# A change to a kernel

A Trainium2 kernel in raw Bass. Each change is traced through the code before it is run; then its result is given, and at the end why.

## The inputs

From the reference program:

~~~python
kernel_name = 'mk_hybrid_d1_jaxref_r8_3c020f'
~~~

The reference program's inputs, by name, type and shape:

~~~text
L0_attn_a_hidden_states: float32 [4, 512, 128]
L0_attn_a_rms1_w: float32 [128]
L0_attn_a_rms2_w: float32 [128]
L0_attn_a_in_proj_w: float32 [128, 512]
L0_attn_a_conv_w: float32 [256, 1, 4]
L0_attn_a_conv_b: float32 [256]
L0_attn_a_x_proj_w: float32 [256, 96]
L0_attn_a_dt_proj_w: float32 [64, 256]
L0_attn_a_dt_proj_b: float32 [256]
L0_attn_a_A_log: float32 [256, 16]
L0_attn_a_D_skip: float32 [256]
L0_attn_a_out_proj_w: float32 [256, 128]
L0_attn_a_router_w: float32 [128, 8]
L0_attn_a_Wg: float32 [8, 128, 512]
L0_attn_a_Wu: float32 [8, 128, 512]
L0_attn_a_Wd: float32 [8, 512, 128]
L0_attn_b_W_dq: float32 [64, 128]
L0_attn_b_W_uq: float32 [128, 64]
L0_attn_b_W_dkv: float32 [64, 128]
L0_attn_b_W_uk: float32 [128, 64]
L0_attn_b_W_uv: float32 [128, 64]
L0_attn_b_W_o: float32 [128, 128]
L0_ffn_w_gate: int32 [384, 128]
L0_ffn_w_up: int32 [384, 128]
L0_ffn_w_down: int32 [128, 384]
~~~

## The kernel

This version passes the check below. Parts that the changes do not touch are left out, as marked.

~~~python
from contextlib import ExitStack
import concourse.bass as bass
from concourse import mybir
F32 = mybir.dt.float32
BF16 = mybir.dt.bfloat16
F32R = mybir.dt.float32r
I32 = mybir.dt.int32
U32 = mybir.dt.uint32
ALU = mybir.AluOpType
ACT = mybir.ActivationFunctionType
AX = mybir.AxisListType.X
P = 128
EPS = 1e-5
NEG = -1.0e38
class Chain:
    def __init__(self, eng, sem):
        self.eng, self.sem, self.n = eng, sem, 0
    def link(self, ins):
        self.n += 1
        ins.then_inc(self.sem, 1)
        self.eng.wait_ge(self.sem, self.n)
def build(nc, x_in, rms1_w, rms2_w, in_proj_w, conv_w, conv_b, x_proj_w, dt_proj_w, dt_proj_b,
          A_log, D_skip, out_proj_w, router_w, Wg, Wu, Wd, W_dq, W_uq, W_dkv, W_uk, W_uv, W_o,
          w_gate, w_up, w_down, out):
    NB, L, D = x_in.shape
    NT = NB * L // P
    TB = L // P
    DI = in_proj_w.shape[1] // 2
    CT = DI // P
    NS = A_log.shape[1]
# ... lines 31 to 39 left out
    HB = 2
    HL = HB * L
# ... lines 42 to 47 left out
    with ctx:
# ... lines 49 to 53 left out
        def bank(k, n=1):
            return ps[:, k, :] if n == 1 else ps[:, k:k + n, :]
# ... lines 56 to 60 left out
        nbr = sb("nb", [P, 2, TB, NROW])
        nb = nbr[:, :, :, 0:D]
# ... lines 63 to 67 left out
        small = sb("small", [P, 4, NT])
# ... lines 69 to 72 left out
        neghalf = sb("neghalf", [P, NT])
# ... lines 74 to 98 left out
        arena = sb("arena", [P, ARENA])
# ... lines 100 to 120 left out
        dtb = carve([CT])
# ... lines 122 to 132 left out
        xc = carve([CT, HL])
        zs = carve([CT, HL])
        delta = carve([CT, HL])
# ... lines 136 to 261 left out
        s_var = sem("variance_ready")
        s_rstd = sem("rstd_ready")
# ... lines 264 to 266 left out
        s_ip = sem("in_proj_done")
        s_xi = sem("xi_ready")
        s_zs = sem("z_ready")
        s_dtr = sem("dt_product_read")
        s_cv = sem("conv_done")
        s_cd = sem("conv_on_dve_done")
        s_cc = sem("conv_on_dve_step")
        s_xc = sem("xc_ready")
# ... lines 275 to 284 left out
        s_dl = sem("delta_ready")
        s_dx = sem("dx_ready")
# ... lines 287 to 295 left out
        s_ys = sem("y_summed")
        s_yg = sem("y_gated")
        s_op = sem("out_proj_done")
        s_r = sem("residual_ready")
# ... lines 300 to 378 left out
        def tiles_of(h):
            return slice(2 * TB * h, 2 * TB * h + 2 * TB)
        DT = (2, 4, 4, 4)
        X_BANK = (4, 0, 4, 4)
        OUT_BANK = (4, 5, 6, 7)
        def state_of(b, n):
            return b * NS + n
        ON_POOL, POOL_LAG, SUM_LAG = ((1, 3, 6, 8, 11, 13), (1, 3, 6, 8, 11, 13), (1, 3, 6, 8, 11, 13), (1, 6)), 2, 2
        NST = NB * NS
        on_pool = [g for g in range(NST) if g % NS in ON_POOL[g // NS]]
# ... lines 389 to 410 left out
        loads += [(dst[:, e:e + 1], src[e * P:e * P + P].rearrange("(p o) -> p o", o=1))
                  for e in range(CT) for dst, src in ((convb, conv_b), (dtb, dt_proj_b), (dsk, D_skip))]
        loads.append((xpw[:, :, :], x_proj_w.rearrange("(e p) n -> p e n", p=P)))
        def turn(rows, cols=P):
            turn.n += 1
            k = [turn.n - 1 - g.start for g in PREPS if g.start < turn.n <= g.stop][0]
            return ps[0:rows, 4, k * P:k * P + cols]
# ... lines 418 to 420 left out
        for src, dst in ((0, wgT), (1, wuT), (2, None)):
            for t in range(HT):
                cs = slice(t * P, t * P + P)
                prep.append((turn(P), wflt[:, src, cs], ident[:], True,
                             wdT[:, t, :] if dst is None else dst[:, cs], 0))
        n0 = len(prep)
        prep += [(turn(QL), auq[:, 0:QL], ident[:], True, auqT[0:QL, :], 0),
                 (turn(P), ao[:, :], ident[:], True, aoT[:, :], 0),
                 (turn(P), adq[0:QL, :], auqT[0:QL, :], False, wqq[:], n0 + 1),
                 (turn(P), auqT[0:QL, :], adq[0:QL, :], False, aqqT[:, :], n0 + 1),
                 (turn(KVL), auv[:, 0:KVL], aoT[:, :], False, av[0:KVL, :], n0 + 2),
                 (turn(KVL), auk[:, 0:KVL], aqqT[:, :], False, akT[0:KVL, :], n0 + 4),
# ... lines 433 to 454 stand in the diff
        turns = (((0, 0, 0), (0, 2, P)), ((1, 0, 0), (1, 2, P)), ((0, 1, 0), (1, 1, 2 * P)), ((0, 3, 0),), ((1, 3, 0),))
        TURNS = len(turns)
        PAIRS, UNITS, LAG = NH // 2, (NH // 4) * TB, 2
        HP = PAIRS // 2
        uses = {"qk": "qk_rest", "o_turn": "o_add", "f_turn": "f_low"}
        PATTERN = (("maxima", 0, "use", "maxima", 1, "values", "maxima", "short"),
                   (0, "use", "maxima", 1, "maxima", "short"))
# ... lines 462 to 466 left out
        for a in range(NB * PAIRS + HP + LAG):
# ... lines 468 to 472 left out
            for i in range(2):
                c = 2 * (a - HP - LAG) + i
                unit = 0 <= c < NB * UNITS
                for part in PATTERN[i]:
# ... lines 477 to 480 left out
                    elif part in (0, 1):
                        if unit:
                            steps.append(("scores", c, part))
                    elif part == "values":
# ... lines 485 to 491 left out
                    elif part == "use":
                        steps += use
                        use = []
                    elif later:
# ... lines 496 to 507 left out
        last = NB - 1
        in_moe = {0: [("h2norm",)], 2: [("h2turn", 1)], 3: [("route",)], 4: [("top_a",)], 5: [("top_b",)],
                  6: [("rank",)], 7: [("slots",)], 8: [("add_r", 0)], 9: [("add_r", 1)], 10: [("add_r", 2)],
                  11: [("add_r", 3)],
                  1: [("h2turn", 0), ("targets", 0)], 22: [("targets", 1)],
# ... lines 513 to 526 left out
        before = [("o_turn", last, 0), ("o_turn", last, 1)] + left
# ... lines 528 to 542 left out
        def _(sp):
            for b in range(NB):
                sp.dma_start(x[:, tiles(b), :], xd[b]).then_inc(s_x[b], 16)
            sp.wait_ge(s_w, 16 * len(loads))
# ... lines 547 to 552 left out
            ):
                sp.dma_start(dst, src).then_inc(s_aw, 16)
            sp.dma_start(wde[:, :, :].rearrange("p e (t d) -> p e t d", t=FT),
                         Wd.rearrange("e (t p) d -> p e t d", p=P)).then_inc(s_wg, 16)
            sp.wait_ge(s_zr, 1)
            for h in range(2):
                sp.dma_start(moe_rows[h].rearrange("(p q) d -> p q d", p=P),
# ... lines 560 to 567 stand in the diff
                sp.dma_start(wgu[:, k, w, :], (Wg, Wu)[w][k]).then_inc(s_wg, 16)
            def spread_b(g):
                b, n = divmod(g, NS)
                wait(sp, s_dbx, g - BS + 1)
                sp.dma_start(bs[:, g % BS, :], bc_rows[b, n:n + 1, :].to_broadcast([P, L])).then_inc(s_bs[g % BS], 16)
            def spread_c(g):
                b, n = divmod(g, NS)
                if g - CS in on_pool:
                    sp.wait_ge(s_hp, pool_count(g - CS))
                else:
                    wait(sp, s_cp, dve_count(g - CS))
                sp.dma_start(cs_rows[:, g % CS, :], bc_rows[b, NS + n:NS + n + 1, :].to_broadcast([P, L])
                             ).then_inc(s_cs[g % CS], 16)
            def store_rows(b):
                sp.wait_ge(s_dts, b + 1)
                sp.dma_start(bc_rows[b], dts[RK:RK + 2 * NS, b % HB, :]).then_inc(s_bt, 16)
            STORE_AT = {0: 0, BS: 1, 28: 2, first_1 + 2: 3}
            for g in range(NST):
                if g in STORE_AT:
                    store_rows(STORE_AT[g])
                if g % NS == 0:
                    sp.wait_ge(s_bt, 16 * (g // NS + 1))
# ... lines 590 to 592 left out
                m = g - NS * HB - 4
# ... lines 594 to 597 left out
            def load_blocks(h):
                sp.wait_ge(s_sc[h], 16 * 2 * TH)
                if h == 0:
                    sp.wait_ge(s_dx, NB)
                    sp.wait_ge(s_ys, NST - NS + 1)
                for q in range(len(CH) - 1):
                    if h == 0 and q == EARLY:
                        sp.wait_ge(s_op, NB)
                    sp.dma_start(xg[h][:, CH[q]:CH[q + 1], :],
                                 moe_rows[h][CH[q] * P:CH[q + 1] * P, :].rearrange("(b p) d -> p b d", p=P)
                                 ).then_inc(s_xg[h][q], 16)
            def load_outputs(b):
                h, c = divmod(b, HB)
                for k in range(YR):
                    sp.wait_ge(s_yst[k], 16 * len([i for i in range(NBLK * (h + 1)) if i % YR == k]))
                sp.dma_start(got[b], moe_out[h][2 * c * L:2 * (c + 1) * L, :].rearrange(
# ... lines 614 to 616 left out
            def place_ones(b):
                sp.wait_ge(s_rows, 1)
                sp.wait_ge(s_kz, b + 1)
                for r in range(2):
                    sp.dma_start(kz[64 * r + QR:64 * r + QR + 24:8, kslot(b), r, :, :],
                                 onesr[0:3, :].unsqueeze(1).to_broadcast([3, PAIRS, L])).then_inc(s_ones[b], 16)
            def place_zeros(b):
                if b == 2:
                    sp.wait_ge(s_fu, tile_number(0, NB - 1, HT - 1) + 1)
                for r in range(2):
                    sp.dma_start(qq[64 * r + QR:64 * r + 64:8, b % SL, :, :],
                                 zeror[0:8, :].unsqueeze(1).to_broadcast([8, PAIRS, L])
                                 ).then_inc(s_qz[b], 16)
            def place(b, w, parts):
                g = kslot(b) if w else b % SL
                for n, part in enumerate(((0, 0, 1, 0, 2, 1, 1), (0, 1, 0, 2, 0, 1, 2))[w]):
                    if part in parts and w == 0:
                        sp.dma_start(qq[n:P:8, g, :, :], qp[:, w, part, :]).then_inc(s_qk[b][w], 16)
                    elif part in parts:
                        for r in range(2):
                            sp.dma_start(kz[64 * r + n:64 * r + 64:8, g, r, :, :],
                                         qp[64 * r:64 * r + 64, w, part, :]).then_inc(s_qk[b][w], 16)
            def place_first(b, w):
                if b >= SL:
                    sp.wait_ge(s_s2, 2 * UNITS * (b - SL + 1))
# ... lines 642 to 645 left out
                sp.wait_ge(s_qh, 2 * b + w + 1)
                place(b, w, (0,))
            def place_rest(b, w):
                sp.wait_ge(s_qp, 2 * (2 * b + w) + 2)
# ... lines 650 to 660 left out
            for b in range(NB):
                sp.wait_ge(s_fa, NB + b + 1)
                sp.dma_start(od[b], x[:, tiles(b), :]).then_inc(s_out, 16)
            sp.wait_ge(s_out, 16 * NB)
        @block.gpsimd
        def _(pool):
            G = nc.gpsimd
            ch = Chain(pool, s_pch)
            G.memset(ident[:], 0.0)
            G.memset(cmask[:], 0.0)
            G.memset(kmask[:], 0.0)
            ch.link(G.memset(neghalf[:], -0.5))
            G.affine_select(out=ident[:], in_=ident[:], compare_op=ALU.not_equal, fill=1.0, base=0,
                            pattern=[[-1, P]], channel_multiplier=1).then_inc(s_const, 1)
            G.affine_select(out=cmask[:, L - P:L], in_=cmask[:, L - P:L], compare_op=ALU.is_ge, fill=NEG,
                            base=0, pattern=[[-1, P]], channel_multiplier=1)
            G.affine_select(out=kmask[:], in_=kmask[:], compare_op=ALU.is_ge, fill=NEG,
                            base=0, pattern=[[1, P]], channel_multiplier=-1)
            G.iota(iota8[:], pattern=[[1, NE]], base=0, channel_multiplier=0,
                   allow_small_or_imprecise_dtypes=True)
            G.memset(onesq[:, :], 1.0)
            ch.link(G.memset(tri[:, :], 1.0))
            G.affine_select(out=tri[:, :], in_=tri[:, :], compare_op=ALU.is_gt, fill=0.0, base=0,
                            pattern=[[1, P]], channel_multiplier=-1)
            G.memset(mk[:, TH, :], 0.0)
            G.memset(ones8[:, :], 1.0)
            G.iota(iota_b[:, :], pattern=[[1, NBLK]], base=0, channel_multiplier=0,
                   allow_small_or_imprecise_dtypes=True)
            ch.link(G.iota(iota_p[:, :], pattern=[[P, NE]], base=0, channel_multiplier=0,
                           allow_small_or_imprecise_dtypes=True))
            pool.sem_inc(s_const, 1)
            for c in range(HB):
                for j in range(TB):
                    G.iota(nbr[:, c, j, D:D + 1], pattern=[[0, 1]], base=2 * P * (TB * c + j), channel_multiplier=2,
                           allow_small_or_imprecise_dtypes=True)
            ch.link(G.memset(blank.rearrange("p q d -> p (q d)"), 0.0))
            G.iota(blank[:, :, D], pattern=[[2, NBLK]], base=2 * NTOK, channel_multiplier=2 * NBLK,
                   allow_small_or_imprecise_dtypes=True).then_inc(s_zr, 1)
            asked = [0]
            def powers(col, width):
                asked[0] += 1
                pool.wait_ge(s_var, asked[0])
                G.tensor_tensor(small[:, 2, col:col + width], small[:, 1, col:col + width],
                                neghalf[:, col:col + width], ALU.pow).then_inc(s_rstd, 1)
            def two_powers(h):
                asked[0] += 1
                pool.wait_ge(s_var, asked[0])
# ... lines 708 to 713 stand in the diff
            G.tensor_copy(wflt[:, :, :], wint[:, :, :]).then_inc(s_wflt, 1)
            def scatter(h, t, k):
                pool.wait_ge(s_sl, h + 1)
                pool.wait_ge(s_zf, 32)
                G.indirect_dma_start(moe_rows[h], bass.IndirectOffsetOnAxis(ap=slotu[:, h, k, t:t + 1], axis=0),
                                     nbr[:, t // TB, t % TB, :], None).then_inc(s_sc[h], 16)
            def put_block(i):
# ... lines 721 to 723 left out
                G.indirect_dma_start(moe_out[h], bass.IndirectOffsetOnAxis(ap=target[:, h, k:k + 1], axis=0),
                                     yb[:, i % YR, :], None).then_inc(s_yst[i % YR], 16)
            def form_dx(b):
                cs = slice(b % HB * L, b % HB * L + L)
                pool.wait_ge(s_dl, b + 1)
                G.tensor_tensor(dx[:, :, cs], delta[:, :, cs], xc[:, :, cs], ALU.mult).then_inc(s_dx, 1)
            DX_AT = {NS - 4: 1, 2 * NS - 1: 2, 3 * NS - 4: 3}
            for b in range(NB):
                cs = slice(b % HB * L, b % HB * L + L)
                pool.wait_ge(s_dx, b + 1)
                for n in range(NS):
# ... lines 735 to 739 left out
                    G.tensor_tensor(dBx[:, g % RING, :, :], dx[:, :, cs],
                                    bs[:, g % BS, :].unsqueeze(1).to_broadcast([P, CT, L]),
                                    ALU.mult).then_inc(s_dbx, 1)
                    p = g - POOL_LAG
                    if p in on_pool:
                        pool.wait_ge(s_cs[p % CS], 16 * (p // CS + 1))
                        pool.wait_ge(s_scan, CT * p + CT)
                        k = sums.index(p)
                        wait(pool, s_ys, k - SUMS + 1)
                        G.tensor_tensor(hC[:, slot(p), :, :], hst[:, p % STATES, :, :],
                                        cs_rows[:, p % CS, :].unsqueeze(1).to_broadcast([P, CT, L]),
                                        ALU.mult).then_inc(s_hp, 1)
# ... lines 752 to 758 stand in the diff
            for j in range(NST - SCATTER_FROM, 2 * TH):
                scatter(0, j // 2, j % 2)
            powers(2 * TB, 2 * TB)
            def clear_keys(b):
                G.memset(kz[:, kslot(b), :, :, :].rearrange("p r j l -> p (r j l)").bitcast(F32), 0.0).then_inc(s_kz, 1)
            def clear_values(b):
                v1 = vv[:, b].rearrange("p t h w -> p (t h) w")
                ch.link(G.memset(v1, 0.0))
                G.memset(v1[:, :, HS:HS + 1], 1.0).then_inc(s_vpad, 1)
            pool.wait_ge(s_op, NB)
            G.memset(onesr[:, :], 1.0)
            G.memset(zeror[:, :], 0.0).then_inc(s_rows, 1)
            def norm(b):
                powers(TB * b, TB)
            def add_output(b, qt):
                pool.wait_ge(s_yn, b * TB + qt + 1)
                G.tensor_tensor(x[:, TB * b + qt, :], x[:, TB * b + qt, :], yn[:, qt, :], ALU.add).then_inc(s_ya, 1)
            def split_qk(b, w):
# ... lines 777 to 780 left out
                G.tensor_copy(qp[:, w, 1, :], qr[:, w, :]).then_inc(s_qp, 1)
                pool.wait_ge(s_qp, 2 * n + 1)
                G.tensor_tensor(qp[:, w, 2, :], qr[:, w, :], qp[:, w, 1, :], ALU.subtract).then_inc(s_qp, 1)
            def split_max(b, q):
# ... lines 785 to 790 left out
                ch.link(G.tensor_copy(first, src))
                ch.link(G.tensor_tensor(rest, src, first, ALU.subtract))
                ch.link(G.tensor_copy(second, rest))
                G.tensor_tensor(third, rest, second, ALU.subtract).then_inc(s_m3, 1)
# ... lines 795 to 814 left out
        def _(act):
            S = nc.scalar
            ch = Chain(act, s_ach)
# ... lines 818 to 839 left out
            def logits(h):
                act.wait_ge(s_rt, h + 1)
                S.copy(wtok[:, tiles_of(h), :],
                       ps[:, (4, 7)[h], 0:2 * TB * NE].rearrange("p (t e) -> p t e", e=NE)).then_inc(s_rx, 1)
            def router_exp(h):
                act.wait_ge(s_rs2, h + 1)
                S.activation(wtok[:, tiles_of(h), :], wtok[:, tiles_of(h), :], ACT.Exp).then_inc(s_re, 1)
            def norm_h2(c):
                act.wait_ge(s_rstd, 3)
                for j in range(TB):
# ... lines 850 to 862 stand in the diff
                ch.link(S.activation(u[:, c, :, :], u[:, c, :, :], ACT.Exp, scale=-1.0))
            def soft_log(c):
                S.activation(u[:, c, :, :], u[:, c, :, :], ACT.Ln, bias=1.0).then_inc(s_u, 1)
            def second_softplus(n):
                if n == 0:
                    row_copy(1)
                    relu_abs(1, 0)
                elif n == 1:
                    relu_abs(1, 1)
                elif n == 2:
                    soft_exp(1)
                elif n == 3:
                    soft_log(1)
            def inputs_0():
                for c in range(HB):
                    banks = ((2, 3, 4, 5), (6, 7, 0, 1))[c]
                    for e in range(CT):
                        act.wait_ge(s_ip, 4 * c + e + 1)
                        S.copy(xip[:, c, e, 4:4 + L], bank(banks[e])).then_inc(s_xi, 1)
                    for e in range(CT):
                        act.wait_ge(s_ip, 4 * c + 2 + e + 1)
                        S.activation(zs[:, e, c * L:c * L + L], bank(banks[2 + e]), ACT.Silu).then_inc(s_zs, 1)
                for c in range(HB):
                    for e, (done, src) in enumerate(((s_cv, bank((2, 6)[c])), (s_cd, v[:, c, 1, :]))):
                        act.wait_ge(done, c + 1)
                        S.activation(xc[:, e, c * L:c * L + L], src, ACT.Silu,
                                     bias=convb[:, e:e + 1]).then_inc(s_xc, 1)
# ... lines 890 to 896 left out
                soft_exp(0)
                soft_log(0)
            def silu_conv(e, c, src):
                S.activation(xc[:, e, c * L:c * L + L], src, ACT.Silu, bias=convb[:, e:e + 1]).then_inc(s_xc, 1)
            def silu_z(e, c, src):
                S.activation(zr[:, e, c * L:c * L + L], src, ACT.Silu).then_inc(s_zs, 1)
            def silus_1():
# ... lines 904 to 920 stand in the diff
                copied[0] += 1
                act.wait_ge(s_ip, 4 * HB + copied[0])
            def copy_ahead(what, c, e):
                cs = slice(c * L, c * L + L)
                if what == "xi":
                    product_made()
                    S.copy(xip[:, c, e, 4:4 + L], bank(XI_BANK[c][e])).then_inc(s_xi, 1)
                elif what == "z":
                    product_made()
                    S.copy(zr[:, e, cs], bank(Z_BANK[c][e])).then_inc(s_xi, 1)
                elif what == "conv":
                    product_made()
                    act.wait_ge(s_dx, c + 1)
                    S.copy(xc[:, e, cs], bank(5)).then_inc(s_xi, 1)
                elif what == "silu":
                    silus_1()
                elif what == "rows":
                    row_copy(HB + c)
                elif what == "relu":
                    act.wait_ge(s_dtp, CT * (HB + c) + e + 1)
                    act.wait_ge(s_dl, HB + c)
                    last = S.activation(xT[:, e, :], bank(DT[HB + c] + e), ACT.Abs, bias=dtb[:, e:e + 1])
                    S.activation(zr[:, e, L:HL], bank(DT[HB + c] + e), ACT.Relu, bias=dtb[:, e:e + 1]).then_inc(s_dtr, 1)
                    if e == CT - 1:
                        ch.link(last)
                elif what == "exp":
                    ch.link(S.activation(xT[:, :, :], xT[:, :, :], ACT.Exp, scale=-1.0))
                elif what == "log":
                    S.activation(xT[:, :, :], xT[:, :, :], ACT.Ln, bias=1.0).then_inc(s_u, 1)
# ... lines 950 to 954 left out
            def decay(g, e):
                b, n = divmod(g, NS)
                c = b % HB
                wait(act, s_scan, CT * (g - 1) + e + 1)
                S.activation(bank(6 + e), delta[:, e, c * L:c * L + L], ACT.Exp,
                             scale=aneg[:, e, n:n + 1]).then_inc(s_da, 1)
            for g in range(NST):
                if g % NS == 0:
                    act.wait_ge(s_dl, g // NS + 1)
                decay(g, 0)
                decay(g, 1)
                if g in on_dve:
# ... lines 967 to 972 stand in the diff
                    prep_copies(PREP_AT.index(g - 2))
                if g in COPY_AT:
                    copy_ahead(*COPY_AT[g])
                if g == ROUTE_AT["input"]:
                    moe_input(0)
                    moe_input(1)
                if g == ROUTE_AT["logits"]:
                    logits(0)
                if g == ROUTE_AT["exp"]:
# ... lines 982 to 1033 left out
            parts = dict(f_turn=f_turn, turn=turn, qk=first_part, vals=vals, place_max=place_max, scores=exps, values=outputs,
                         h2turn=lambda c: moe_input(HB + c), route=lambda: logits(1), top_a=lambda: router_exp(1))
# ... lines 1036 to 1089 left out
        def _(dve):
            V = nc.vector
            ch = Chain(dve, s_dch)
            count = {"var": 0}
            def moments(src, b, n=TB):
# ... lines 1095 to 1100 left out
                ch.link(last)
            def power(n):
                count["var"] += 1
                n.then_inc(s_var, 1)
                dve.wait_ge(s_rstd, count["var"])
            def normalise(dst, src, t, rcol):
                return V.tensor_scalar(dst, src, mv[:, t, 0:1], rcol, ALU.subtract, ALU.mult)
            for c in range(HB):
                V.memset(xip[:, c, :, 0:4], 0.0)
            def norm_start(h):
                sl = tiles_of(h)
# ... lines 1112 to 1114 left out
                V.tensor_scalar(small[:, 0, sl], mv[:, sl, 1], EPS, None, ALU.add)
                count["var"] += 1
                V.tensor_scalar(small[:, 1, sl], mv[:, sl, 1], 1.0 + EPS, EPS * EPS, ALU.mult, ALU.add).then_inc(s_var, 1)
            def norm_rows(h):
                dve.wait_ge(s_rstd, h + 1)
                for c in range(HB):
# ... lines 1121 to 1123 left out
                    for j in range(TB):
                        t = TB * b + j
                        last = normalise(nb[:, c, j, :], x[:, t, :], t, small[:, 3, t:t + 1])
                    last.then_inc(s_nb, 1)
            def residual_rows(h):
                for t in range(2 * TB * h, 2 * TB * h + 2 * TB):
                    last = normalise(r[:, t, :], x[:, t, :], t, small[:, 2, t:t + 1])
                ch.link(last)
# ... lines 1132 to 1136 left out
            V.tensor_scalar(aneg[:, :, :], aneg[:, :, :], -1.0, None, ALU.mult)
            V.tensor_copy(identb[:], ident[:])
            for e in range(CT):
                if e == 0:
                    for k in range(DC):
                        V.tensor_scalar(convd[:, k, :], ident[:], convw[:, e, k:k + 1], None, ALU.mult)
                last = V.tensor_scalar(dskd[:, e, :], ident[:], dsk[:, e:e + 1], None, ALU.mult)
            last.then_inc(s_dconst, 1)
            def top_a(h):
                sl = tiles_of(h)
                dve.wait_ge(s_rx, h + 1)
                ch.link(V.tensor_reduce(m8[:, sl], wtok[:, sl, :], AX, ALU.max))
                V.tensor_tensor(wtok[:, sl, :], wtok[:, sl, :], m8[:, sl].unsqueeze(2).to_broadcast([P, TH, NE]),
                                ALU.subtract).then_inc(s_rs2, 1)
            def top_b(h):
                sl = tiles_of(h)
                dve.wait_ge(s_re, h + 1)
                wait(dve, s_rk, h)
                ch.link(V.tensor_reduce(m8[:, sl], wtok[:, sl, :], AX, ALU.add))
                ch.link(V.reciprocal(m8[:, sl], m8[:, sl]))
                ch.link(V.tensor_tensor(wtok[:, sl, :], wtok[:, sl, :], m8[:, sl].unsqueeze(2).to_broadcast([P, TH, NE]),
                                        ALU.mult))
                for t in range(TH * h, TH * h + TH):
                    last = V.max(rmax[:, t, :], wtok[:, t, :])
                ch.link(last)
                for t in range(TH * h, TH * h + TH):
                    last = V.max_index(ridx[:, t, :], rmax[:, t, :], wtok[:, t, :])
                ch.link(last)
                ch.link(V.tensor_copy(ridf[:, :, :].rearrange("p k t -> p t k"), ridx[:, sl, 0:2]))
# ... lines 1166 to 1169 left out
                ch.link(last)
                V.tensor_tensor(mk[:, 0:TH, :], req[0], req[1], ALU.add).then_inc(s_mk, 1)
            def find_slots(h, ranks):
                dve.wait_ge(s_rk, h + 1)
                tot = ranks[:, TH, :]
                ch.link(V.tensor_tensor(scmp[:, 0:NE, :], tot.unsqueeze(2).to_broadcast([P, NE, NE]),
                                        iota_p[:, :].unsqueeze(1).to_broadcast([P, NE, NE]), ALU.is_gt))
                ch.link(V.tensor_reduce(nblk[:, :], scmp[:, 0:NE, :], AX, ALU.add))
                ch.link(V.tensor_tensor_scan(incl[:, :], ones8[:, :], nblk[:, :], 0.0, ALU.mult, ALU.add))
                V.tensor_tensor(scmp[:, :, :], incl[:, :].unsqueeze(1).to_broadcast([P, NBLK, NE]),
                                iota_b[:, :].unsqueeze(2).to_broadcast([P, NBLK, NE]), ALU.is_le)
                ch.link(V.tensor_tensor(excl[:, :], incl[:, :], nblk[:, :], ALU.subtract))
                V.tensor_reduce(ebk[:, h, :], scmp[:, :, :], AX, ALU.add)
                last = V.tensor_copy(nbr[:, :, :, D + 1:D + 2].rearrange("p c j o -> p (c j o)"), ridf[:, 0, :])
                ch.link(V.scalar_tensor_tensor(slots[:, :, :], excl[:, :].unsqueeze(1).to_broadcast([P, TH, NE]), float(P),
                                               ranks[:, 0:TH, :], ALU.mult, ALU.add))
                for k in range(2):
                    last = V.tensor_tensor(sprod[:, k], req[k], slots[:, :, :], ALU.mult)
                ch.link(last)
                V.tensor_scalar(ebt[:, h, :], ebk[:, h, :], float(NE - 1), None, ALU.min).then_inc(s_eb, 1)
                ch.link(V.tensor_reduce(slotf[:, :, :], sprod[:, :, :, :], AX, ALU.add))
                V.tensor_copy(slotu[:, h, :, :], slotf[:, :, :]).then_inc(s_sl, 1)
            def rank_bank(h):
                return ps[:, (5, 7)[h], 0:(TH + 1) * NE].rearrange("p (t e) -> p t e", e=NE)
            def conv_1(b, acc, turn):
                V.tensor_scalar(acc, xip[:, b % HB, 1, 1:1 + L], convw[:, 1, 0:1], None, ALU.mult).then_inc(s_cc, 1)
                for k in range(1, DC):
                    dve.wait_ge(s_cc, (DC - 1) * turn + k)
                    V.scalar_tensor_tensor(acc, xip[:, b % HB, 1, 1 + k:1 + k + L], convw[:, 1, k:k + 1], acc,
                                           ALU.mult, ALU.add).then_inc(s_cd if k == DC - 1 else s_cc, 1)
# ... lines 1200 to 1210 stand in the diff
            first_conv(1)
            residual_rows(0)
            residual_rows(1)
            for k in range(DC):
                V.tensor_scalar(convd1[:, k, :], ident[:], convw[:, 1, k:k + 1], None, ALU.mult)
            def form_delta(b):
# ... lines 1217 to 1224 stand in the diff
                for c in range(HB):
                    b = HB * h + c
                    dve.wait_ge(s_op, b + 1)
                    V.tensor_tensor(r[:, tiles(b), :], bank(OUT_BANK[b]).rearrange("p (j d) -> p j d", j=TB),
                                    r[:, tiles(b), :], ALU.add).then_inc(s_r, 1)
            def residual_moments(h):
                dve.wait_ge(s_r, HB * h + HB)
                sl = tiles_of(h)
                moments(r, HB * h, 2 * TB)
                ch.link(V.tensor_tensor(small[:, 3, sl], mv[:, sl, 0], mv[:, sl, 0], ALU.mult))
                ch.link(V.tensor_tensor(small[:, 3, sl], small[:, 3, sl], mv[:, sl, 1], ALU.add))
                count["var"] += 1
                V.tensor_scalar(small[:, 1, sl], small[:, 3, sl], EPS, None, ALU.add).then_inc(s_var, 1)
            def h2_norm(h, asked):
                dve.wait_ge(s_rstd, asked)
                dve.wait_ge(s_sc[0], 16 * 2 * TH)
                for c in range(HB):
                    for j in range(TB):
                        t = TB * (HB * h + c) + j
                        last = V.tensor_scalar(nb[:, c, j, :], r[:, t, :], small[:, 2, t:t + 1], None, ALU.mult)
                    last.then_inc(s_h2, 1)
            form_delta(0)
            dve.wait_ge(s_dl, 1)
            V.tensor_tensor(dx[:, :, 0:L], delta[:, :, 0:L], xc[:, :, 0:L], ALU.mult).then_inc(s_dx, 1)
            def scan(g, e):
# ... lines 1250 to 1257 left out
                V.tensor_tensor_scan(hst[:, g % STATES, e, :], bank(6 + e), dBx[:, g % RING, e, :], 0.0,
                                     ALU.mult, ALU.add).then_inc(s_scan, 1)
            def weigh(g):
# ... lines 1261 to 1265 left out
                wait(dve, s_ys, k - SUMS + 1)
                if k == LAST_FREE:
                    dve.wait_ge(s_dl, HB)
                V.tensor_tensor(hC[:, slot(g), :, :], hst[:, g % STATES, :, :],
                                bank(2 + dve_count(g) % 2).unsqueeze(1).to_broadcast([P, CT, L]), ALU.mult).then_inc(s_hc, 1)
            def gate(b):
                dve.wait_ge(s_ys, state_of(b, NS))
                h, c = divmod(b, HB)
                cs = slice(c * L, c * L + L)
                dve.wait_ge(s_zs, 2 * max(b + 1, HB))
                V.tensor_tensor(zs[:, :, cs], bank(0, 2), (zs, zr)[h][:, :, cs], ALU.mult).then_inc(s_yg, 1)
            for g in range(NST):
                b, n = divmod(g, NS)
                scan(g, 0)
                if DELTA_AT.get(g, 0) == HB:
                    form_delta(HB)
                if g and g - 1 != SILU_AT:
                    weigh(g - 1)
                if b and n == 1:
                    gate(b - 1)
# ... lines 1286 to 1297 stand in the diff
                    top_b(0)
                if g == ROUTE_AT["slots"]:
                    find_slots(0, rank_bank(0))
            weigh(NST - 1)
            gate(NB - 1)
            add_residual(1)
            residual_moments(1)
            asked_h2 = count["var"]
            def targets(h):
                for q in range(len(CH) - 1):
                    dve.wait_ge(s_xg[h][q], 16)
                ch.link(V.tensor_tensor(second, xg[h][:, :, D + 1], ebk[:, h, :], ALU.not_equal))
                V.tensor_tensor(target[:, h, :], second, xg[h][:, :, D], ALU.add).then_inc(s_dst, 1)
            def add_r(b):
                V.tensor_tensor(x[:, tiles(b), :], x[:, tiles(b), :], r[:, tiles(b), :], ALU.add).then_inc(s_xr, 1)
            def combine(b):
# ... lines 1314 to 1316 left out
                for k in range(2):
                    for j in range(TB):
                        t = TB * b + j
                        last = V.scalar_tensor_tensor(x[:, t, :], got[b][:, j, k, :], rmax[:, t, k:k + 1],
                                                      x[:, t, :], ALU.mult, ALU.add)
# ... lines 1322 to 1324 left out
                    else:
                        ch.link(last)
            ln_n = [0]
            def layernorm_start(b):
                sl = slice(TB * b, TB * b + TB)
                moments(x, b)
                count["var"] += 1
                V.tensor_scalar(small[:, 1, sl], mv[:, sl, 1], EPS, None, ALU.add).then_inc(s_var, 1)
            def layernorm_end(b, k, done):
                dve.wait_ge(s_rstd, count["var"])
                for j in range(TB):
                    t = TB * b + j
                    last = normalise(nb[:, k, j, :], x[:, t, :], t, small[:, 2, t:t + 1])
# ... lines 1338 to 1362 left out
            def maxima(b, j, n):
# ... lines 1364 to 1368 left out
                for r, qt, col in turns[n]:
                    w = (qt + 1) * P
                    last = V.tensor_tensor_reduce(out=junk[:, m % 2, col:col + w], in0=ps[:, 4 + m % 2, col:col + w],
                                                  in1=cmask[:, L - w:L], scale=-1.0, scalar=3.0e38,
                                                  op0=ALU.add, op1=ALU.min,
                                                  accum_out=nm[:, b % 2, qt, r, j:j + 1])
                last.then_inc(s_mx, 1)
            def finish(b, qt):
# ... lines 1377 to 1382 left out
                V.tensor_tensor(yn[:, qt, :].rearrange("p (h d) -> p h d", d=HS), o[:, :, 0:HS],
                                rs[:, qt, :].unsqueeze(2).to_broadcast([P, NH, HS]), ALU.mult).then_inc(s_yn, 1)
# ... lines 1385 to 1388 left out
            def block_out(i):
                dve.wait_ge(s_dn, i + 1)
                wait(dve, s_yst[i % YR], 16 * (i // YR))
                V.tensor_copy(yb[:, i % YR, :], ps[:, 6, 0:D]).then_inc(s_yb, 1)
            def hid(p, b, f):
# ... lines 1394 to 1400 left out
                V.tensor_tensor(hidden(p, b)[:, f, :], fsg[:, n % 2, :], bank(2 + n % 2), ALU.mult).then_inc(s_fh, 1)
            def down_bank(p, b):
                return 4 + b % 2 if p else (7, 7, 6, 6)[b]
            def add(p, b):
                q = p * NB + b
                dve.wait_ge(s_fd, q + 1)
                V.scalar_tensor_tensor(x[:, tiles(b), :], bank(down_bank(p, b)).rearrange("p (j d) -> p j d", j=TB),
                                       DQ * DQ, x[:, tiles(b), :], ALU.mult, ALU.add).then_inc(s_fa, 1)
            parts.update(f_add=lambda b: add(0, b), tile=lambda b, f: hid(0, b, f))
            for m, what in enumerate(items):
                dve.wait_ge(s_sg, m + 1)
                dve.wait_ge(s_u2, m + 1)
                if what[0] == "block":
                    i = what[1]
                    wait(dve, s_dn, i - 1)
                    V.tensor_tensor(hs[:, i % 2, :], sg[:, m % 2, :], bank(2 + m % 2), ALU.mult).then_inc(s_hm, 1)
# ... lines 1417 to 1419 left out
                else:
                    b, f = what[1:]
                    wait(dve, s_fd, b)
                    V.tensor_tensor(fh0[:, f, :], sg[:, m % 2, :], bank(2 + m % 2), ALU.mult).then_inc(s_hm, 1)
# ... lines 1424 to 1426 left out
            for b in range(NB):
                for f in range(HT):
                    hid(1, b, f)
                    if f == 1 and b:
                        add(1, b - 1)
                    attend(parts, in_ffn.get((b, f), []))
            add(1, NB - 1)
        @block.tensor
        def _(pe):
# ... lines 1436 to 1439 left out
            def turn_input(h, c, k):
                pe.wait_ge(s_nb, HB * h + c + 1)
                for j in range(TB):
                    last = T.transpose(ps[:, k, j * P:j * P + P], nb[:, c, j, :], ident[:])
# ... lines 1444 to 1452 left out
            def turn_h2(b):
                pe.wait_ge(s_h2, b + 1)
                for j in range(TB):
                    last = T.transpose(ps[:, (4, 5, 7, 7)[b], j * P:j * P + P], nb[:, b % HB, j, :], ident[:])
                last.then_inc(s_tr2, 1)
            def router(h):
# ... lines 1459 to 1473 left out
            def x_proj(h, c):
                last_bank = X_BANK[HB * h + c]
                for e in range(CT):
                    last = mm(ps[0:RK + 2 * NS, last_bank, :], xpw[:, e, :], xc[:, e, c * L:c * L + L],
                              start=(e == 0), stop=(e == CT - 1))
                last.then_inc(s_pj, 1)
            def dt_proj(h, c):
                pe.wait_ge(s_dts, HB * h + c + 1)
                for e in range(CT):
                    mm(bank(DT[HB * h + c] + e), dtw[0:RK, e * P:e * P + P], dts[0:RK, c, :]).then_inc(s_dtp, 1)
            def out_proj(h, behind=None):
# ... lines 1485 to 1493 left out
            def taps(o, c, some):
# ... lines 1495 to 1497 left out
            def inputs_0():
                for c in range(HB):
                    pe.wait_ge(s_xT, c + 1)
                    banks = ((2, 3, 4, 5), (6, 7, 0, 1))[c]
                    for m in range(4):
                        mm(bank(banks[m]), ipw[:, m * P:m * P + P], mamba_in(0, c)).then_inc(s_ip, 1)
                pe.wait_ge(s_dconst, 1)
                for c in range(HB):
                    pe.wait_ge(s_xi, 2 * c + 2)
                    taps(bank((2, 6)[c]), c, range(DC)).then_inc(s_cv, 1)
# ... lines 1508 to 1512 left out
                for c in range(HB):
                    pe.wait_ge(s_zs, 2 * c + 2)
                    pe.wait_ge(s_xc, 2 * c + 2)
                    x_proj(0, c)
                    dt_proj(0, c)
            def taps_1(o, c, some):
                for k in some:
                    last = mm(o, convd1[:, k, :], xip[:, c, 1, 1 + k:1 + k + L], start=(k == 0), stop=(k == DC - 1))
# ... lines 1521 to 1527 stand in the diff
                        wait(pe, s_xi, 4 + 2 * c + e if c or e else 0)
                    mm(bank(XI_BANK[c][e]), ipw[:, e * P:e * P + P], mamba_in(1, c)).then_inc(s_ip, 1)
                elif what == "z":
                    if c == 0:
                        pe.wait_ge(s_xi, 4 + (4, 6)[e])
                    elif e == 0:
                        pe.wait_ge(s_sl, 1)
                    else:
                        pe.wait_ge(s_wpc, NPREP)
# ... lines 1537 to 1546 stand in the diff
                        taps(bank(5), c, (0, 1))
                    else:
# ... lines 1549 to 1565 stand in the diff
                for e in range(CT):
                    mm(bank(e), dskd[:, e, :], xc[:, e, c * L:c * L + L], stop=False)
            def ysum(g):
                if g in on_pool:
                    pe.wait_ge(s_hp, pool_count(g))
                else:
                    pe.wait_ge(s_hc, dve_count(g))
                src = hC[:, slot(g), :, :]
                for e in range(CT):
                    last = mm(bank(e), ident[:], src[:, e, :], start=False, stop=(g % NS == NS - 1))
                last.then_inc(s_ys, 1)
# ... lines 1577 to 1582 left out
            skip(0)
            for g in range(NST):
                if g:
                    b, n = divmod(g - 1, NS)
                    if b and n == 0:
                        pe.wait_ge(s_yg, b)
                        skip(b)
# ... lines 1590 to 1596 stand in the diff
                if g in AHEAD:
                    ahead(*AHEAD[g])
                if g == ROUTE_AT["h2turn"]:
                    pe.wait_ge(s_dl, NB)
                    pe.wait_ge(s_r, HB)
                    turn_h2(0)
                    turn_h2(1)
                if g == ROUTE_AT["router"]:
                    router(0)
                if g == ROUTE_AT["rank"]:
                    rank(0)
            sum_up(NST - 1)
            def block_turn(i):
# ... lines 1610 to 1616 left out
                T.transpose(ps[:, 5, 0:P], xg[h][:, k, 0:D], ident[:]).then_inc(s_xt, 1)
            out_proj(1, block_turn)
            def turn_last(c):
                pe.wait_ge(s_r, NB)
# ... lines 1621 to 1639 left out
            def down(i, e):
                pe.wait_ge(s_hm, item("block", i) + 1)
                wait(pe, s_yb, i)
                for f in range(FT):
                    last = mm(ps[:, 6, 0:D], hs[:, i % 2, f * P:f * P + P],
                              wde[:, bass.ds(e, 1), f * D:f * D + D].rearrange("p o d -> p (o d)"),
# ... lines 1646 to 1648 left out
            def bank7(reader, count):
                for s, n in bank7_read[0]:
                    pe.wait_ge(s, n)
                bank7_read[0] = list(zip(reader, count))
            def turn(b):
                pe.wait_ge(s_an, b + 1)
                bank7((s_axT,), (b + 1,))
                for j in range(TB):
                    last = T.transpose(ps[:, 7, j * P:j * P + P], nb[:, b % 2, j, :], ident[:])
# ... lines 1658 to 1814 left out
~~~

## The check

Each version is built for the chip and then run in the instruction-level simulator with its race detector on. The run must end, and the outputs must be finite and agree with the reference within bounds. A version can fail by a data race, a semaphore race, a deadlock, NaN or inf, wrong values, a read of memory that it has not written, or a refusal by the build. The simulator fills memory that was never written with NaN and refuses most reads of bytes that still belong to an earlier tile.

## Change 1, to the kernel above

~~~diff
--- before.py
+++ after.py
@@ -433,22 +433,23 @@
                  (turn(P), adkv[0:KVL, :], akT[0:KVL, :], False, mT[:], n0 + 6),
                  (turn(P), adkv[0:KVL, :], av[0:KVL, :], False, vx[:], n0 + 5)]
         NPREP = len(prep)
-        PREP_AT = [5, 7, 9, 52, 54, 56]
+        PREP_AT = [2, 4, 6, 52, 54, 56]
         first_1 = NS * HB
-        AHEAD = {6: ("xi", 0, 0), 8: ("xi", 0, 1), 10: ("xi", 1, 0), 11: ("xi", 1, 1), 12: ("taps", 0, 0), 13: ("taps", 0, 1),
-                 14: ("z", 0, 0), 15: ("taps1", 0, 0), 16: ("taps1", 0, 1), 17: ("z", 0, 1), 18: ("taps", 1, 0),
-                 19: ("taps", 1, 1), 22: ("x_proj", 0, 0), 24: ("dt_proj", 0, 0), 28: ("x_proj", 1, 0), 30: ("dt_proj", 1, 0),
-                 first_1 + 2: ("out_proj", 0, 0), 58: ("z", 1, 0), 60: ("z", 1, 1)}
-        COPY_AT = {8: ("xi", 0, 0), 10: ("xi", 0, 1), 12: ("xi", 1, 0), 13: ("xi", 1, 1), 15: ("conv", 0, 0),
-                   16: ("z", 0, 0), 18: ("conv", 0, 1), 19: ("z", 0, 1), 21: ("silu", 0, 0), 24: ("rows", 0, 0),
+        AHEAD = {3: ("xi", 0, 0), 5: ("xi", 0, 1), 7: ("xi", 1, 0), 8: ("xi", 1, 1), 9: ("taps", 0, 0), 10: ("taps", 0, 1),
+                 11: ("z", 0, 0), 12: ("taps1", 0, 0), 13: ("taps1", 0, 1), 14: ("z", 0, 1), 15: ("taps", 1, 0),
+                 16: ("taps", 1, 1), 18: ("taps1", 1, 0), 19: ("taps1", 1, 1), 22: ("x_proj", 0, 0), 24: ("dt_proj", 0, 0),
+                 28: ("x_proj", 1, 0), 30: ("dt_proj", 1, 0), first_1 + 2: ("out_proj", 0, 0), 58: ("z", 1, 0), 60: ("z", 1, 1)}
+        COPY_AT = {5: ("xi", 0, 0), 7: ("xi", 0, 1), 9: ("xi", 1, 0), 10: ("xi", 1, 1), 12: ("conv", 0, 0),
+                   13: ("z", 0, 0), 15: ("conv", 0, 1), 16: ("z", 0, 1), 21: ("silu", 0, 0), 24: ("rows", 0, 0),
                    26: ("relu", 0, 0), 27: ("relu", 0, 1), 28: ("exp", 0, 0), 29: ("log", 0, 0), 30: ("rows", 1, 0),
                    32: ("relu", 1, 0), 33: ("relu", 1, 1), 34: ("exp", 1, 0), 35: ("log", 1, 0)}
         SILU_AT = 21
         XI_BANK, Z_BANK = ((5, 5), (5, 4)), ((4, 4), (5, 4))
         DELTA_AT = {4: 1, 30: 2, 36: 3}
         RESIDUAL_AT = first_1 + 3
-        NORM_AT = (first_1 + 5, first_1 + 6)
-        ROUTE_AT = {"power": first_1 + 6, "h2turn": first_1 + 7, "input": first_1 + 9, "router": first_1 + 10,
+        SQUARES_AT = first_1 + 4
+        NORM_AT = (first_1 + 6, first_1 + 7)
+        ROUTE_AT = {"power": first_1 + 6, "h2turn": first_1 + 8, "input": first_1 + 9, "router": first_1 + 10,
                     "logits": first_1 + 11, "top_a": first_1 + 12, "exp": first_1 + 13, "top_b": first_1 + 14,
                     "rank": first_1 + 15, "slots": first_1 + 17}
         SCATTER_FROM = first_1 + 18
@@ -560,8 +561,8 @@
                              blank).then_inc(s_zf, 16)
             def expert_weights(m):
                 if m == 0:
-                    sp.wait_ge(s_ip, 4 * HB + 9)
-                    sp.wait_ge(s_cd, HB + 1)
+                    sp.wait_ge(s_ip, 4 * HB + 10)
+                    sp.wait_ge(s_cd, HB)
                     sp.wait_ge(s_dtp, CT * NB)
                     sp.wait_ge(s_bt, 16 * NB)
                 k, w = divmod(m, 2)
@@ -708,6 +709,12 @@
                 sl = tiles_of(h)
                 G.tensor_tensor(small[:, 2:4, sl], small[:, 0:2, sl], neghalf[:, sl].unsqueeze(1).to_broadcast([P, 2, 2 * TB]),
                                 ALU.pow).then_inc(s_rstd, 1)
+            def mean_powers(h):
+                asked[0] += 1
+                pool.wait_ge(s_var, asked[0])
+                sl = tiles_of(h)
+                ch.link(G.tensor_scalar(small[:, 1, sl], small[:, 3, sl], 1.0 / D, EPS, ALU.mult, ALU.add))
+                G.tensor_tensor(small[:, 2, sl], small[:, 1, sl], neghalf[:, sl], ALU.pow).then_inc(s_rstd, 1)
             for h in range(HB):
                 two_powers(h)
             pool.wait_ge(s_aw, 16 * 9)
@@ -752,7 +759,7 @@
                     if g in DX_AT:
                         form_dx(DX_AT[g])
                     if g == ROUTE_AT["power"]:
-                        powers(0, 2 * TB)
+                        mean_powers(0)
                     j = g - SCATTER_FROM
                     if j >= 0:
                         scatter(0, j // 2, j % 2)
@@ -850,13 +857,23 @@
                     t = TB * c + j
                     last = S.activation(nb[:, c, j, :], r[:, t, :], ACT.Copy, scale=small[:, 2, t:t + 1])
                 last.then_inc(s_h2, 1)
+            def squares(h):
+                for c in range(HB):
+                    act.wait_ge(s_r, HB * h + c + 1)
+                    for j in range(TB):
+                        t = TB * (HB * h + c) + j
+                        last = S.activation(nb[:, c, j, :], r[:, t, :], ACT.Square, accum_out=small[:, 3, t:t + 1])
+                last.then_inc(s_var, 1)
             def row_copy(b):
                 act.wait_ge(s_pj, b + 1)
                 S.copy(dts[0:RK + 2 * NS, b % HB, :], ps[0:RK + 2 * NS, X_BANK[b], :]).then_inc(s_dts, 1)
             def relu_abs(c, e):
                 act.wait_ge(s_dtp, CT * c + e + 1)
                 last = S.activation(u[:, c, e, :], bank(DT[c] + e), ACT.Abs, bias=dtb[:, e:e + 1])
-                S.activation(bank(DT[c] + e), bank(DT[c] + e), ACT.Relu, bias=dtb[:, e:e + 1])
+                if c == 0:
+                    S.activation(bank(DT[c] + e), bank(DT[c] + e), ACT.Relu, bias=dtb[:, e:e + 1])
+                else:
+                    S.activation(delta[:, e, L:HL], bank(DT[c] + e), ACT.Relu, bias=dtb[:, e:e + 1]).then_inc(s_dtr, 1)
                 if e == CT - 1:
                     ch.link(last)
             def soft_exp(c):
@@ -904,17 +921,16 @@
                 act.wait_ge(s_xi, 2 * HB + 8)
                 for e in range(CT):
                     silu_conv(e, 0, xc[:, e, 0:L])
-                act.wait_ge(s_ip, 4 * HB + 9)
                 act.wait_ge(s_dx, HB)
-                silu_conv(0, 1, bank(5))
+                for e in range(CT):
+                    act.wait_ge(s_ip, 4 * HB + 9 + e)
+                    silu_conv(e, 1, bank(5 - e))
                 for e in range(CT):
                     silu_z(e, 0, zr[:, e, 0:L])
-                act.wait_ge(s_cd, HB + 1)
-                silu_conv(1, 1, xc[:, 1, L:HL])
                 S.preload_act_table_set("natural_log_exp_and_others")
             def late_silus():
                 for e in range(CT):
-                    act.wait_ge(s_ip, 4 * HB + 10 + e)
+                    act.wait_ge(s_ip, 4 * HB + 11 + e)
                     silu_z(e, 1, bank(Z_BANK[1][e]))
             copied = [0]
             def product_made():
@@ -967,6 +983,8 @@
                     copy_c(g)
                 if g < NS:
                     second_softplus(g)
+                if g == SQUARES_AT:
+                    squares(0)
                 if g in NORM_AT:
                     norm_h2(g - NORM_AT[0])
                 if g - 2 in PREP_AT:
@@ -1200,11 +1218,6 @@
             def first_conv(b):
                 dve.wait_ge(s_xi, 2 * b + 2)
                 conv_1(b, v[:, b, 1, :], b)
-            def last_conv():
-                dve.wait_ge(s_xi, 4 * HB)
-                dve.wait_ge(s_dx, HB)
-                dve.wait_ge(s_ys, NS + 1)
-                conv_1(NB - 1, xc[:, 1, L:HL], HB)
             norm_start(1)
             first_conv(0)
             norm_rows(1)
@@ -1217,8 +1230,11 @@
                 c = b % HB
                 cs = slice(c * L, c * L + L)
                 dve.wait_ge(s_u, b + 1)
-                if b < HB:
+                if b == 0:
                     V.tensor_tensor(delta[:, :, cs], bank(DT[c], 2), u[:, c, :, :], ALU.add).then_inc(s_dl, 1)
+                elif b == 1:
+                    dve.wait_ge(s_dtr, CT)
+                    V.tensor_tensor(delta[:, :, cs], delta[:, :, cs], u[:, c, :, :], ALU.add).then_inc(s_dl, 1)
                 else:
                     V.tensor_tensor(delta[:, :, cs], zr[:, :, L:HL], xT[:, :, :], ALU.add).then_inc(s_dl, 1)
             def add_residual(h):
@@ -1286,12 +1302,11 @@
                 scan(g, 1)
                 if g == SILU_AT:
                     weigh(g)
-                    last_conv()
                 if DELTA_AT.get(g, HB) != HB:
                     form_delta(DELTA_AT[g])
                 if g == RESIDUAL_AT:
                     add_residual(0)
-                    residual_moments(0)
+                    count["var"] += 1
                 if g == ROUTE_AT["top_a"]:
                     top_a(0)
                 if g == ROUTE_AT["top_b"]:
@@ -1521,7 +1536,7 @@
                 return last
             def ahead(what, c, e):
                 if what == "xi":
-                    pe.wait_ge(s_dl, HB)
+                    pe.wait_ge(s_dtr, CT)
                     if (c, e) == (1, 1):
                         pe.wait_ge(s_wpc, PREPS[2].stop)
                     else:
@@ -1537,10 +1552,10 @@
                     mm(bank(Z_BANK[c][e]), ipw[:, (2 + e) * P:(3 + e) * P], mamba_in(1, c)).then_inc(s_ip, 1)
                 elif what == "taps1":
                     if e == 0:
-                        pe.wait_ge(s_xi, 4 + 5)
-                        taps_1(bank(5), c, (0, 1))
+                        pe.wait_ge(s_xi, 4 + (5, 8)[c])
+                        taps_1(bank(5 - c), c, (0, 1))
                     else:
-                        taps_1(bank(5), c, (2, 3)).then_inc(s_ip, 1)
+                        taps_1(bank(5 - c), c, (2, 3)).then_inc(s_ip, 1)
                 elif what == "taps":
                     if e == 0:
                         pe.wait_ge(s_xi, 4 + (3, 7)[c])
@@ -1549,17 +1564,14 @@
                         taps(bank(5), c, (2, 3)).then_inc(s_ip, 1)
                 elif what == "x_proj":
                     if c == 0:
-                        pe.wait_ge(s_xi, 4 + 8)
-                        pe.wait_ge(s_xc, 2 * HB + 2)
+                        pe.wait_ge(s_xc, 4 * HB)
                     else:
-                        pe.wait_ge(s_dtr, CT)
-                        pe.wait_ge(s_xc, 4 * HB)
+                        pe.wait_ge(s_dtr, 2 * CT)
                     x_proj(1, c)
                 elif what == "dt_proj":
-                    pe.wait_ge(s_xc, 2 * HB + 3)
                     dt_proj(1, c)
                 elif what == "out_proj":
-                    pe.wait_ge(s_dtr, CT * HB)
+                    pe.wait_ge(s_dtr, 3 * CT)
                     out_proj(0)
             def skip(b):
                 c = b % HB
@@ -1590,7 +1602,7 @@
                     sum_up(g - 1)
                 if g in PREP_AT:
                     q = PREP_AT.index(g)
-                    pe.wait_ge(s_dl, HB)
+                    pe.wait_ge(s_dtr, CT)
                     if g >= first_1:
                         pe.wait_ge(s_sl, 1)
                     prepare(q)
~~~

### Trace

1. Hunks in diff order.
 - Tables: the first three preps and the xi/taps/z (0, ·)/taps1 (0, ·) entries move three states earlier. New `taps1` (1,·) at 18 and 19. SQUARES_AT is 36, NORM_AT (38, 39), h2turn 40.
 - SP `expert_weights`: s_ip 17 to 18, s_cd 3 to 2.
 - Pool: `mean_powers` on small rows 1, 2, 3; s_var, s_rstd.
 - ACT: `squares` writes nb and small row 3 and raises s_var. `relu_abs(1, e)` writes delta[:, e, L:HL] and raises s_dtr. `silus_1` reads banks 5 and 4; late waits go up by one.
 - DVE: `last_conv` removed, `form_delta(1)` in place in delta, moments replaced by a bare count.
 - PE: s_dl waits become s_dtr waits; `taps_1` uses bank 5-c; x_proj, dt_proj and out_proj waits change.

2. s_ip counts. `inputs_0` gives 8. Then xi at 3, 5, 7, 8 give 9 to 12; taps c=0 (end g=10) 13; z00 14; taps1 c=0 (g=13) 15; z01 16; taps c=1 (end g=16) 17; taps1 c=1 (g=19) 18; z at 58 and 60 give 19 and 20. The eight `product_made` calls wait for 9 to 16 in the same order. `silus_1` waits 17 and 18, `late_silus` 19 and 20. The counts agree.

3. Banks 4 and 5. s_xi goes 5, 6, 7, 8 (xi), 9 (conv 0), 10 (z00), 11 (conv 1), 12 (z01). On bank 5, xi01 waits 5, xi10 waits 6, taps c=0 waits 7, taps1 c=0 waits 9, taps c=1 waits 11. On bank 4, xi11 waits for the first preps' copies, z00 waits 8, z01 waits 10, taps1 c=1 waits 4+8=12. Each equals the last reader's increment. `x_proj(1,0)` writes bank 4 after `s_xc` reaches 8, when both silus have read banks 5 and 4. `x_proj(1,1)` waits s_dtr 4: two from relu_abs(1), two from the relu at 26 and 27. out_proj waits 6, reached at 33. These close.

4. Does dropping `s_dl >= HB` expose bank 4 or 5 to DVE? `form_delta(1)` now reads delta and u only. ACT's Abs and Relu are the bank readers, and s_dtr=2 follows both. DVE waits s_dtr CT before it reads delta. For convd1, written by DVE without an increment, PE has waited on s_hc (`ysum(0)`) long before taps1 at 12. What delta's bytes held earlier in the arena is left out.

5. Squares. ACT at g=36 waits s_r 1 and 2, which DVE raises at g=35 after out_proj at PE 34. Earlier s_var increments are the two of `norm_start`, so ACT's is the third, and `mean_powers` asks for 3. The next DVE increment is in `residual_moments(1)`, behind `top_a(0)`, whose s_rx ACT raises after squares. No other increment can meet that wait. small row 3 was last read in DVE's `norm_rows`, before s_r. nb was last read by PE's `turn_input`, before products ACT has waited for. `norm_h2` rewrites nb only after s_rstd 3. Sum of squares times 1/D plus EPS matches mean² plus variance plus EPS. Pool's two instructions are linked, all in SBUF. The value and order are sound.

6. Deadlock check. PE at g=8 waits for ACT's prep copy at g=8, which needs PE's prepare at 6. PE at 15 waits for ACT's conv copy at 15, which needs s_ip 15 from PE 13. PE at 22 waits for silus at ACT 21, which need PE 19. ACT 38 needs Pool 38, which needs ACT 36. No cycle in these.

7. SP: expert weights wait for s_ip 18, so taps_1's reads of xip are over. The two first convs account for s_cd=2. Closed.

8. Who still reads xc[:, :, L:HL] when `silu_conv(e, 1, ...)` overwrites it? The readers are `x_proj(0,1)`, `form_dx(1)` (closed by `s_dx, HB`) and PE's `skip(1)`: `mm(bank(e), dskd[:, e, :], xc[:, e, c * L:c * L + L], stop=False)`. skip(1) is issued at PE g=17, where divmod(16,16)=(1,0), after `pe.wait_ge(s_yg, b)`.
 In the old order taps c=1 ended at g=19, so s_ip 17 came after skip(1) and protected e=0. The removed `last_conv` protected e=1 with `dve.wait_ge(s_ys, NS + 1)`. Now s_ip 17 comes from g=16, before skip(1). For e=1, s_ip 18 comes at g=19 and still covers it. For e=0, the write of xc[:, 0, L:HL] waits only for s_ip 17 and s_dx 2.

9. Does another path order e=0? ACT reaches silus_1 at g=21 after `decay(21, 1)`, so after DVE scan(20,1). Before that scan DVE has run weigh up to 18 (19 belongs to Pool), and `gate(0)`, whose wait is s_ys 16, before skip(1). skip(1) is implied only by s_ys 17, because `ysum(16)` is the seventeenth. weigh(18) waits `k - SUMS + 1` with k about 18, so SUMS would have to be 2 or less. Pool's product for 17 is similar. SUMS is left out. But `if k == LAST_FREE: dve.wait_ge(s_dl, HB)` runs on DVE, which raises s_dl to 2 only at g=4, after weigh(3). So LAST_FREE is the index of a product near the fifth or later, which suggests a ring of about four or more slots. Then weigh(18) proves only about s_ys 15. The s_ip waits between (16 at ACT g=16) stop before skip(1) too.

10. Weighing. Counts, banks, squares and delta close. The open access is ACT's write of xc[:, 0, L:HL] against PE's read in skip(1). PE would usually be ahead in time, so values may well come out right, but no printed semaphore orders them and the race detector should report the pair. The left-out copy_c waits and SUMS are the remaining doubt. The forecast is a data race.

Verdict before the run: it fails with a data race (chance of passing: 27 in 100).

### Result

The version failed with a data race.

~~~text
RaceCondition: Single-core race (core 0)
WRITE(arena) without proper synchronization with prior op READ(arena) which is PE instruction #104, but this WRITE is only synchronized with PE instructions through #103.
Prior Instruction I-6117 :  PE Matmult wait:S[y_gated]>=1 out=[dt.float32@ps_set:[[4096, 128], [1, 512]]] in=[dt.float32@arena_set+6672:[[44000, 128], [1, 512]], dt.float32@arena_set+1776:[[44000, 128], [1, 128]]] start_tensor_calc=True stop_tensor_calc=False tile_size=(128, 128) tile_position=(0, 0) 
Current Instruction I-1678 : ACT Activation wait:S[in_proj_done]>=17 out=[dt.float32@arena_set+6672:[[44000, 128], [1, 512]]] in=[dt.float32@ps_set+2560:[[4096, 128], [1, 512]], dt.float32@arena_set+1224:[[44000, 128], [1, 1]], 1, 0] func=ActivationFunctionType.Silu  update:S[xc_ready]++1
~~~

## Trying a fix

Step 8 found it: I-6117 is `skip(1)` reading `xc[:, 0, L:HL]` at arena+6672 after `s_yg` 1. I-1678 is `silu_conv(0, 1, bank(5))`, whose `s_ip` 17 precedes that read. `silus_1` needs the removed `s_ys, NS + 1` wait before both conv writes.

~~~diff
--- before.py
+++ after.py
@@ -923,4 +923,5 @@
                     silu_conv(e, 0, xc[:, e, 0:L])
                 act.wait_ge(s_dx, HB)
+                act.wait_ge(s_ys, NS + 1)
                 for e in range(CT):
                     act.wait_ge(s_ip, 4 * HB + 9 + e)
~~~

PE issues `skip(1)` before its seventeenth `s_ys` increment, so both writes of `xc[:, :, L:HL]` now follow the read. ACT has already issued `decay(21, 1)`, and the old `last_conv` put the same wait behind the silus, so a cycle is unlikely. PE first waits for these silus at g=22. The main risk is another race hidden behind this one, around `delta`, `squares` or a left-out arena neighbour; the other printed counts close. Chance of passing: 83 in 100.

The patched version passed the check.

The run confirms the added `act.wait_ge(s_ys, NS + 1)`; the patched version was not run on a chip. It cures the fault: `ysum(16)` makes the seventeenth increment, behind `skip(1)`. The e = 1 write needed no help, since its s_ip 18 already follows that read. The change keeps its earlier schedule, but both writes now also wait for `ysum(16)`. The forecast's "behind the silus" is wrong for the last one: through `s_cd, HB + 1`, `silu_conv(1, 1, ...)` came after the `s_ys` wait in `last_conv`.

## Why change 1 failed

The deciding rule comes from the message: a write must be ordered after the earlier read. In the passing kernel taps c=1 ended at g = 19, so increment 17 stood behind `skip(1)`. The Trainium skill states that matmuls start and complete in program order, so an increment on a later matmul covers the read. The skill calls unsynchronised access to the same memory by two engines a real hazard, so a late PE on a chip could read the new xc and give wrong values (not run).

The trace in hindsight. The forecast before the first run was right. Step 8 decided it and holds: it listed the readers of xc[:, :, L:HL], placed `skip(1)` at g = 17 and increment 17 at g = 16, and saw that e = 1 stays covered by 18.

Step 9 rested on a guess: the values of SUMS and LAST_FREE are not printed, and a ring of "about four or more slots" was inferred from `if k == LAST_FREE`. The message settles that doubt: neither the scan path nor the left-out `copy_c` waits cover the read. The patched version passes with the squares, the in-place delta and the bank waits unaltered, which supports steps 3 to 7 in the simulator.

To carry over. When a producer's work moves earlier in a schedule and a wait on its semaphore keeps or changes its count, list every access on that engine that the old increment followed, and check that the new increment still follows it or that another wait covers it. When a block is removed, check which buffer its waits protected.
